# A change to a kernel

A Trainium2 kernel in raw Bass. Each change is traced through the code before it is run; then its result is given, and at the end why.

## The inputs

From the reference program:

~~~python
kernel_name = 'mk_perceiver_d1_seqx_r2_c3dde8'
~~~

The reference program's inputs, by name, type and shape:

~~~text
x: float32 [1, 512, 512]
ctx_768: float32 [1, 8192, 384]
L0_xattn_Wq: float32 [512, 512]
L0_xattn_bq: float32 [512]
L0_xattn_Wk: float32 [384, 512]
L0_xattn_bk: float32 [512]
L0_xattn_Wv: float32 [384, 512]
L0_xattn_bv: float32 [512]
L0_xattn_W1: float32 [512, 1024]
L0_xattn_b1: float32 [1024]
L0_xattn_W2: float32 [1024, 512]
L0_xattn_b2: float32 [512]
L0_attn_Wqkv: float32 [512, 1536]
L0_attn_Wout: float32 [512, 512]
L0_ffn_w_gate: float32 [1408, 512]
L0_ffn_w_up: float32 [1408, 512]
L0_ffn_w_down: float32 [512, 1408]
~~~

## The kernel

This version passes the check below. Parts that the changes do not touch are left out, as marked.

~~~python
from contextlib import ExitStack
import numpy as np
import concourse.bass as bass
from concourse import mybir
ALU = mybir.AluOpType
ACT = mybir.ActivationFunctionType
AX = mybir.AxisListType
F32 = mybir.dt.float32
F16 = mybir.dt.float16
BF16 = mybir.dt.bfloat16
U32 = mybir.dt.uint32
P = 128
T = 512
D = 512
TT = T // P
# ... lines 16 to 20 left out
HD = D // H
G = 4
# ... lines 23 to 31 left out
QB = 16
WSCALE = 256.0
PRODUCTS = ((0, 0), (0, 1), (1, 0))
SCALE = float(HD) ** -0.5
# ... lines 36 to 40 left out
S_BANKS = 3
# ... lines 42 to 47 left out
EARLY = (DK + 1) * 3 * D + DK * D + 2 * T + 3 * P
# ... lines 49 to 54 left out
        self.eng, self.sem, self.n, self.moving = eng, sem, 0, 0
# ... lines 56 to 61 left out
    def wait(self):
        self.eng.wait_ge(self.sem, self.n + self.moving)
# ... lines 64 to 66 left out
def wait(eng, sem, value):
    if not (isinstance(value, int) and value <= 0):
        eng.wait_ge(sem, value)
def constants():
    half = HD // 2
    theta = (1.0 / np.float32(10000.0) ** (np.arange(half, dtype=np.float32) / np.float32(half))).astype(np.float32)
    freqs = np.arange(T, dtype=np.float32)[None, :] * np.tile(theta, 2 * HG)[:, None]
    rot = np.zeros((P, P), np.float32)
    for h in range(HG):
        for d in range(half):
            rot[h * HD + d + half, h * HD + d] = -1.0
            rot[h * HD + d, h * HD + d + half] = 1.0
    q, k = np.arange(P)[:, None], np.arange(P)[None, :]
    return {
        "cos": np.cos(freqs).astype(np.float32),
        "sin": np.sin(freqs).astype(np.float32),
        "rot": rot,
# ... lines 84 to 88 left out
def perceiver(nc, a, out):
    with ExitStack() as whole:
# ... lines 91 to 96 left out
        k_dram = nc.dram_tensor("k_scratch", [H, 2 * HD, M], F16)
        v_dram = nc.dram_tensor("v_scratch", [H, P, M // P, HD], F32)
        o_dram = nc.dram_tensor("o_scratch", [H * HD, T], F32)
        wq_dram = [nc.dram_tensor(f"fp4_{n}", [2, P, INNER * D // P], F16) for n in ("gate", "up", "down")]
        sb = sb_in(whole)
        x = sb("x", [P, TT, D])
        ident = sb("ident", [P, P])
        identh = sb("identh", [P, P], F16)
# ... lines 105 to 128 left out
        def shifted(piece, chunk, *matrices):
# ... lines 130 to 132 left out
            for n, c in matrices:
                halves = room[:, at:at + n * c].bitcast(F16).rearrange("p (n s c) -> p n s c", n=n, s=2)
# ... lines 135 to 139 left out
        q_stack = piece([H, T], F16)
# ... lines 141 to 144 left out
        neg_max = piece([2, TT], F16)
# ... lines 146 to 148 left out
        xnT_q = piece([DK, T])
        qf = piece([G, T])
        b2 = piece([D])
        xattn = whole.enter_context(ExitStack())
        k_first = sb_in(xattn)("k_first", [P, M + CHK], F16)
# ... lines 154 to 158 left out
        pv_sum = piece([2, T])
        V_EARLY = M // P - 2 * BT
        sem = sem_in(xattn)
# ... lines 162 to 177 left out
        def layer_norm_vector(dve, chain, var_ready, sd_ready, k, xn, xn_ready, first=0, tiles=range(TT)):
# ... lines 179 to 192 left out
            for t in tiles:
                nc.vector.tensor_scalar(xn[:, t, :], x[:, t, :], mv[:, t, 0:1], r2[:, t:t + 1],
                                        ALU.subtract, ALU.mult).then_inc(xn_ready, 1)
# ... lines 196 to 204 left out
        with ExitStack() as st:
# ... lines 206 to 208 left out
            w_hi = sb("w_hi", [P, 2, CK, D], F16)
            w_lo = sb("w_lo", [P, 2, CK, D], F16)
            bq = sb("bq", [P, G])
            bk = sb("bk", [P, G])
            q_hi = sb("q_hi", [P, G, T], F16)
            q_lo = sb("q_lo", [P, G, T], F16)
            yT_hi = sb("yT_hi", [P, 2, CK, BLK], F16)
            yT_lo = sb("yT_lo", [P, 2, CK, BLK], F16)
            k_hi = sb("k_hi", [P, 2, G, BLK], F16)
            k_lo = sb("k_lo", [P, 2, G, BLK], F16)
# ... lines 219 to 228 left out
            w_out = sb("w_out", [P, 3, 2, UN], F16)
# ... lines 230 to 292 left out
            def _(sp):
# ... lines 294 to 308 left out
                def store_keys(i, u):
                    wait(sp, klo_ready, (2 * i + u + 1) * G)
                    wait(sp, khi_ready, (2 * i + u + 1) * G)
                    for at, half in enumerate((k_hi, k_lo, k_hi)):
                        sp.dma_start(k_first[at * HD:(at + 1) * HD, (2 * i + u) * BLK:(2 * i + u + 1) * BLK],
                                     half[0:HD, u, 0]).then_inc(k_out[u], 16)
# ... lines 315 to 407 left out
            def _(act):
                for w in range(2):
                    act.wait_ge(cross_in[w], 16)
                    nc.scalar.activation(w_hi[:, w], wkv[:, w], ACT.Copy, scale=WSCALE).then_inc(wsplit_hi, 1)
                    if w == 0:
                        act.wait_ge(yT_ready, 1)
                        nc.scalar.activation(yT_hi[:, 0], yT_ps[:], ACT.Copy).then_inc(yhi_ready, 1)
                act.wait_ge(bias_in, 32)
                def keys_out(i, u):
                    for g in range(G):
# ... lines 418 to 422 left out
                        nc.scalar.activation(kf[:, g % 2], k_ps[:, g % 2], ACT.Identity, bias=bk[:, g:g + 1],
                                             scale=1.0 / WSCALE).then_inc(kf_ready, 1)
                        nc.scalar.activation(k_hi[:, u, g], k_ps[:, g % 2], ACT.Identity, bias=bk[:, g:g + 1],
                                             scale=1.0 / WSCALE).then_inc(khi_ready, 1)
                def y_high(i, u):
                    wait(act, yT_ready, 2 * i + u + 2)
                    wait(act, v_ready, (2 * i + u) * BT)
                    nc.scalar.activation(yT_hi[:, 1 - u], yT_ps[:], ACT.Copy).then_inc(yhi_ready, 1)
                def values_out(i, u, tiles=range(BT)):
                    for t in tiles:
# ... lines 433 to 435 left out
                        nc.scalar.activation(v[:, u, :, t, :], v_ps[:, t % 2].rearrange("p (h d) -> p h d", d=HD),
                                             ACT.Copy, scale=1.0 / WSCALE).then_inc(vs_ready, 1)
# ... lines 438 to 445 left out
                for k in range(DK):
                    act.wait_ge(turned, k + 1)
                    nc.scalar.activation(xnT_q[:, k], v_ps[:, k % 2], ACT.Copy).then_inc(turned_out, 1)
# ... lines 449 to 463 left out
                nc.scalar.activation(q_stack[KROWS:KROWS + 1, 0, :], pre_ps[KROWS:KROWS + 1, :], ACT.Copy).then_inc(row_set, 1)
            @block.vector
            def _(dve):
                chain = Chain(dve, dve_chain)
                for w in range(2):
                    dve.wait_ge(wsplit_hi, w + 1)
                    nc.vector.scalar_tensor_tensor(out=w_lo[:, w].rearrange("p k n -> p (k n)"),
                                                   in0=wkv[:, w].rearrange("p k n -> p (k n)"), scalar=WSCALE,
                                                   in1=w_hi[:, w].rearrange("p k n -> p (k n)"),
                                                   op0=ALU.mult, op1=ALU.subtract).then_inc(wsplit_lo, 1)
                    if w == 0:
                        dve.wait_ge(yhi_ready, 1)
                        nc.vector.tensor_tensor(yT_lo[:, 0], yT_ps[:], yT_hi[:, 0], ALU.subtract).then_inc(ylo_ready, 1)
                dve.wait_ge(ident_in, 16)
                nc.vector.tensor_copy(identh[:], ident[:]).then_inc(const_ready, 1)
                def key_low(i, u, g):
# ... lines 480 to 482 left out
                    nc.vector.tensor_tensor(k_lo[:, u, g], kf[:, g % 2], k_hi[:, u, g], ALU.subtract).then_inc(klo_ready, 1)
                def y_low(i, u):
                    wait(dve, yhi_ready, 2 * i + u + 2)
                    nc.vector.tensor_tensor(yT_lo[:, 1 - u], yT_ps[:], yT_hi[:, 1 - u], ALU.subtract).then_inc(ylo_ready, 1)
# ... lines 487 to 502 left out
                def subtract(i, w):
                    wait(dve, wq_ready, 3 * i + w)
                    nc.vector.tensor_tensor(grid[:], qs[:], qr[:], ALU.subtract).then_inc(q_done, 1)
                def halves(i, w):
                    wait(dve, wq_ready, 3 * i + w + 1)
                    wait(dve, w_unit_out[w], 16 * i)
                    chain.link(nc.vector.tensor_scalar(w_out[:, w, 0], w_whole[:], WSCALE, None, ALU.mult))
                    nc.vector.scalar_tensor_tensor(out=w_out[:, w, 1], in0=w_whole[:], scalar=WSCALE, in1=w_out[:, w, 0],
                                                   op0=ALU.mult, op1=ALU.subtract).then_inc(halved, 1)
# ... lines 512 to 519 left out
                for w in range(3):
                    STEPS += [(scales, w)] + ([(halves, w - 1)] if w else []) + [(rounder, w), (add, w), (subtract, w)]
# ... lines 522 to 553 left out
                for g in range(G):
                    dve.wait_ge(qf_ready, g + 1)
                    dve.wait_ge(qhi_ready, g + 1)
                    nc.vector.tensor_tensor(q_lo[:, g], qf[:, g], q_hi[:, g], ALU.subtract).then_inc(qlo_ready, 1)
# ... lines 558 to 681 left out
        cos = piece([T])
        sin = piece([T])
        rot = piece([P])
# ... lines 685 to 689 left out
        with ExitStack() as st:
            stage = "attend_"
            sb, ps, sem = sb_in(st, stage), ps_in(st, stage), sem_in(st, stage)
            k_rest = sb("k_rest", [P, M - CHK], F16)
            prob = sb("prob", [P, PSLOTS, BT, T])
            vh_odd = sb("vh_odd", [P, M // P, HD])[:]
            vh = (vh_even, vh_odd)
            oT = sb("oT", [P, DK, T])
            oT_halves = sb("oT_halves", [P, 2, DK, T], F16)
            hT = sb("hT", [P, 2, T])
            hT_halves = k_first[:, 0:M].rearrange("p (s m t) -> p s m t", s=2, m=FM)
            piece = carve(early)
            piece([H, T], F16)
            sum_pool = piece([2, POOL_TILES * T])
            recip = sb("recip", [P, P])
            o_out = sb("o_out", [P, 2, P])
            banks = ps("banks", [P, S_BANKS + PRE_BANKS + 2, T])
            s_ps = banks[:, 0:S_BANKS]
# ... lines 708 to 773 left out
            def _(sp):
# ... lines 775 to 836 left out
                for dst, n in ((cos, "c_cos"), (sin, "c_sin"), (rot, "c_rot"), (mask, "c_mask")):
                    sp.dma_start(dst[:], a[n]).then_inc(const_in, 16)
            @block.tensor
            def _(pe):
# ... lines 841 to 865 left out
                def scores(i, s, q, t):
# ... lines 867 to 872 left out
                    for c in range(P // HD):
                        last = nc.tensor.matmul(s_ps[c * HD:(c + 1) * HD, s_bank[n], :], key_rows[:, c * HD:(c + 1) * HD],
# ... lines 875 to 898 left out
                def denominator(i, s):
# ... lines 900 to 906 left out
                    for n in range(tiles):
                        for t in range(TT):
                            last = nc.tensor.matmul(den_ps[t * HD:(t + 1) * HD, 0:P], ones[:],
                                                    sum_pool[:, s, n * T + t * P:n * T + (t + 1) * P],
# ... lines 911 to 1006 left out
            def _(act):
                def copy_row(h, bank):
                    act.wait_ge(row_ready, h + 1)
                    nc.scalar.activation(q_stack[KROWS:KROWS + 1, h, :], pre_ps[KROWS:KROWS + 1, bank, :],
                                         ACT.Copy).then_inc(row_set, 1)
                def read_pv(i, s):
# ... lines 1013 to 1015 left out
                    nc.scalar.activation(pv_sum[:, s], pv_ps[:], ACT.Copy).then_inc(pv_read, 1)
                O_HIGH_AT = (8, 10, 12)
                def head(i, s, first, last):
                    h = 2 * i + s
                    before = (i, 0) if s else (i - 1, 1)
                    for q in range(QUADS):
# ... lines 1022 to 1031 left out
                        for t in range(BT):
                            act.wait_ge(s_ready, BT * Q + t + 1)
                            nc.scalar.activation(prob[:, q % PSLOTS, t, :], s_ps[:, s_bank[BT * q + t]], ACT.Exp,
                                                 scale=SCALE).then_inc(p_ready, 1)
# ... lines 1036 to 1053 left out
                for m in range(FM):
                    act.wait_ge(h_ready, m + 1)
                    nc.scalar.activation(hT_halves[:, 0, m], banks[:, h_bank[m]], ACT.Relu, bias=b1[:, m:m + 1],
                                         scale=1.0 / WSCALE).then_inc(h_high, 1)
                    wait(act, h_low, m - 1)
                    nc.scalar.activation(hT[:, m % 2], banks[:, h_bank[m]], ACT.Relu, bias=b1[:, m:m + 1],
                                         scale=1.0 / WSCALE).then_inc(h_whole, 1)
            @block.vector
            def _(dve):
# ... lines 1063 to 1082 left out
                def split_weights(n):
# ... lines 1084 to 1088 left out
                    nc.vector.tensor_scalar(halves[:, 0], chunk, WSCALE, None, ALU.mult).then_inc(mlp_high, 1)
                    dve.wait_ge(mlp_high, n + 1)
                    nc.vector.scalar_tensor_tensor(out=halves[:, 1], in0=chunk, scalar=WSCALE, in1=halves[:, 0],
                                                   op0=ALU.mult, op1=ALU.subtract).then_inc(mlp_split, 1)
# ... lines 1093 to 1095 left out
                def sum_tiles(q):
                    sums = sum_pool[:, 1, 0:DVE_TILES * T].rearrange("p (n t) -> p n t", n=DVE_TILES)
# ... lines 1098 to 1107 left out
                def out_low(k):
                    dve.wait_ge(o_high, k + 1)
                    nc.vector.scalar_tensor_tensor(out=oT_halves[:, 1, k], in0=oT[:, k], scalar=bv[:, k:k + 1],
                                                   in1=oT_halves[:, 0, k], op0=ALU.add, op1=ALU.subtract).then_inc(o_low, 1)
                local_chunks = [(wqkv[:, k], wqkv_halves[:, k]) for k in range(DK)]
                def split_local(n):
# ... lines 1114 to 1117 left out
                    nc.vector.tensor_scalar(halves[:, 0], chunk, WSCALE, None, ALU.mult).then_inc(local_high, 1)
                    dve.wait_ge(local_high, n + 1)
                    nc.vector.scalar_tensor_tensor(out=halves[:, 1], in0=chunk, scalar=WSCALE, in1=halves[:, 0],
                                                   op0=ALU.mult, op1=ALU.subtract).then_inc(local_split, 1)
# ... lines 1122 to 1137 left out
                            if q < LAST_SUMMED:
                                sum_tiles(q)
                            if q in SPLIT_AT:
                                split_weights(SPLIT_AT.index(q))
                            if q in O_LOW_AT:
                                out_low(O_LOW_AT.index(q))
                head(0, 0, True, 2)
                head(0, 1, False, 2)
                for i in range(1, LASTPAIR):
                    head(i, 0, False, 2)
                    head(i, 1, False, 2)
                head(LASTPAIR, 0, False, 1)
                head(LASTPAIR, 1, False, 0)
                invert(LASTPAIR, 1)
                scale_out(LASTPAIR, 1, out_bank)
                split_weights(len(SPLIT_AT))
                out_low(DK - 1)
                for m in range(FM):
                    dve.wait_ge(h_whole, m + 1)
                    nc.vector.tensor_tensor(hT_halves[:, 1, m], hT[:, m % 2], hT_halves[:, 0, m], ALU.subtract).then_inc(h_low, 1)
                    if m == 0:
                        split_weights(len(SPLIT_AT) + 1)
                for t in range(TT):
                    split_local(t)
                    dve.wait_ge(y_ready, t + 1)
                    nc.vector.scalar_tensor_tensor(out=x[:, t], in0=banks[:, y_bank[t]], scalar=1.0 / WSCALE, in1=x[:, t],
                                                   op0=ALU.mult, op1=ALU.add).then_inc(y_added, 1)
                    if t < TT - 1:
                        dve.wait_ge(y_added, t + 1)
                        nc.vector.bn_stats(stats[:, t, :], x[:, t, :]).then_inc(stats_taken, 1)
                dve.wait_ge(y_added, TT)
                dve.wait_ge(stats_taken, TT - 1)
                dve.wait_ge(local_split, DK)
            @block.gpsimd
            def _(pool):
                def add_up(i, s, q):
                    Q = quad_no(i, s, q)
                    n = pool_tiles(q)
                    sums = sum_pool[:, s, 0:n * T].rearrange("p (n t) -> p n t", n=n)
                    if q:
                        pool.wait_ge(p_ready, BT * Q + n)
                    if q == 1:
                        wait(pool, den_ready, 2 * i + s - 1)
                        nc.gpsimd.tensor_tensor(sums, prob[:, 0, 0:n], prob[:, 1, 0:n],
                                                ALU.add).then_inc(pool_summed, 2)
                    elif q > 1:
                        pool.wait_ge(pool_summed, Q)
                        nc.gpsimd.tensor_tensor(sums, sums, prob[:, q % PSLOTS, 0:n],
                                                ALU.add).then_inc(pool_summed, 1)
                for s in range(2):
                    for q in range(QUADS):
                        add_up(0, s, q)
                for i in range(1, LASTPAIR):
                    for s in range(2):
                        for q in range(QUADS):
                            add_up(i, s, q)
                for q in range(QUADS):
                    add_up(LASTPAIR, 0, q)
        xattn.close()
        turned_area = sb_in(whole)("turned_area", [P, 2 * DK * INNER])
        piece = carve(turned_area)
        wT = [piece([2, DK, INNER], F16) for w in range(2)]
        wdT = carve(early)([2, IK, D], F16)
        wT_in = [sem_in(whole)(f"wT_in{w}") for w in range(3)]
        w_rows = [wq_dram[w][:].rearrange("s p (r c) -> s (p r) c", c=D) for w in range(2)]
        w_rows.append(wq_dram[2][:].rearrange("s p (r c) -> s (p r) c", c=INNER))
        piece = carve(late)
        xnT = piece([2, DK, T], F16)
        oT = piece([2, G, T], F16)
        first_xn = piece([D])
        first_n = piece([D])
        first_r = piece([D])
        first_xq = piece([D])
        first_max = piece([D // QB])
        first_scale = piece([D // QB])
        first_inv = piece([D // QB])
        first_ready = sem_in(whole)("first_ready")
        ROOT = 2.0 ** 63.5 * 0.98
        with ExitStack() as st:
            stage = "local_"
# ... lines 1218 to 1223 stand in the diff
            t_cos = piece([2, T])
            t_sin = piece([2, T])
            rotated = piece([2, T])
            r_hi = piece([2, G, T], F16)
            r_lo = piece([2, G, T], F16)
            kq_stack = sb("kq_stack", [P, 2, H, T], F16)
            v = sb("v_local", [P, TT, D])
            KW = 3 * P
            top = sb("top", [P, 2, 2 * D // P])
            total = sb("total", [P, 2, H])
            inv = sb("inv", [P, 2, H])
            pr = sb("pr", [P, 3, 2, D])
            prT = sb("prT", [P, 4, 2, D])
            s_ps = ps("sl_ps", [P, 2, 2, D])
            t_ps = ps("t_ps", [P, 2, D])
            o_ps = ps("ol_ps", [P, 2, D])
            consts = sem("consts")
            turned = sem("turned_l")
            turned_high = sem("turned_high")
            turned_out = sem("turned_out_l")
            qk_ready = sem("qk_ready")
            qk_out = sem("qk_out")
            rot_ready = sem("rot_ready")
            cos_done = sem("cos_done")
            roped = sem("roped")
            r_high = sem("r_high")
            r_low = sem("r_low")
            stacked = sem("stacked")
            v_ready = sem("v_ready_l")
            v_read = sem("v_read_l")
            s_ready = sem("s_ready_l")
            top_ready = sem("top_ready")
            p_ready = sem("p_ready_l")
            inv_ready = sem("inv_ready")
            p_scaled = sem("p_scaled")
            pT_ready = sem("pT_ready")
            pT_read = sem("pT_read")
            o_ready = sem("o_ready_l")
            o_high = sem("o_high_l")
            o_read = sem("o_read_l")
            y_ready = sem("y_ready_l")
            y_added = sem("y_added_l")
            dve_chain = sem("dve_chain_l")
            seen = [(max(0, t - WINDOW // P), min(t, WINDOW // P) + 1) for t in range(TT)]
            per_bank = [D // (nk * P) for _, nk in seen]
            units = [(t, h) for t in range(TT) for h in range(0, H, 2 * per_bank[t])]
            heads = [2 * per_bank[t] for t, _ in units]
            upto = [sum(heads[:n + 1]) for n in range(len(units))]
            groups_of = [[g for g in range(G) if h < (g + 1) * HG <= h + heads[n]] for n, (t, h) in enumerate(units)]
            closes = {n: t for n, (t, h) in enumerate(units) if h + heads[n] == H}
            def place(n, j):
                t, h = units[n]
                return j // per_bank[t], j % per_bank[t] * seen[t][1] * P
            def used(n):
                t = units[n][0]
                return per_bank[t] * seen[t][1] * P
            block = st.enter_context(nc.Block())
            @block.sync
            def _(sp):
                for kind in range(2):
                    sp.wait_ge(r_high, G * (kind + 1))
                    sp.wait_ge(r_low, G * (kind + 1))
                    for i in range(HG):
                        heads = kq_stack[:, kind].rearrange("p (g i) t -> p i g t", i=HG)
                        rows_i = slice(i * HD, (i + 1) * HD)
                        for at, half in enumerate((r_hi, r_lo, r_hi) if kind == 0 else (r_hi, r_hi, r_lo)):
                            sp.dma_start(heads[at * HD:(at + 1) * HD, i], half[rows_i, kind]).then_inc(stacked, 16)
                sp.wait_ge(stacked, 16 * 2 * 3 * HG)
                sp.wait_ge(v_ready, TT)
                for w, dst in enumerate(wT + [wdT]):
                    for half in range(2):
                        sp.dma_start(dst[:, half], w_rows[w][half], transpose=True).then_inc(wT_in[w], 16)
            @block.gpsimd
            def _(pool):
# ... lines 1298 to 1303 stand in the diff
                    nc.gpsimd.tensor_tensor(t_cos[:, m % 2], qk[:, m % 2], cos[:], ALU.mult).then_inc(cos_done, 1)
            @block.scalar
            def _(act):
                layer_norm_scalar(act, var_ready, sd_ready, 2)
                for k in range(DK):
                    act.wait_ge(turned, k + 1)
                    nc.scalar.activation(xnT[:, 0, k], s_ps[:, 1, k % 2], ACT.Copy).then_inc(turned_high, 1)
                def high(m):
                    act.wait_ge(roped, m + 1)
                    nc.scalar.activation(r_hi[:, m // G, m % G], rotated[:, m % 2], ACT.Copy,
                                         scale=(1.0, SCALE)[m // G]).then_inc(r_high, 1)
                for m in range(2 * G):
                    if m >= 2:
# ... lines 1317 to 1322 stand in the diff
                for t in range(TT):
                    act.wait_ge(v_ready, t + 1)
                    nc.scalar.activation(v[:, t], t_ps[:, t % 2], ACT.Copy, scale=1.0 / WSCALE).then_inc(v_read, 1)
                def turn_out(n):
                    t, h = units[n]
                    act.wait_ge(pT_ready, n + 1)
                    if n >= 4:
                        act.wait_ge(o_ready, sum(len(g) for g in groups_of[:n - 3]))
                    nc.scalar.activation(prT[:, n % 4, :, 0:used(n)], t_ps[:, :, 0:used(n)], ACT.Copy).then_inc(pT_read, 1)
                def exps(n):
                    t, h = units[n]
                    act.wait_ge(top_ready, n + 1)
                    wait(act, pT_ready, n - 2)
                    if h == 0 and t >= 2:
                        act.wait_ge(inv_ready, n - 1)
                    for j in range(heads[n]):
                        b, col = place(n, j)
                        w = seen[t][1] * P
                        nc.scalar.activation(pr[:, n % 3, b, col:col + w], s_ps[:, n % 2, b, col:col + w], ACT.Exp,
                                             bias=top[:, n % 2, j:j + 1],
                                             accum_out=total[:, t % 2, h + j:h + j + 1]).then_inc(p_ready, 1)
                for n in range(len(units) + 4):
                    if 2 <= n < len(units) + 2:
                        turn_out(n - 2)
                    if n < len(units):
                        exps(n)
                    if n - 4 in closes:
                        t = closes[n - 4]
                        act.wait_ge(o_ready, G * (t + 1))
                        nc.scalar.activation(oT[:, 0, :, t * P:(t + 1) * P], o_ps[:, t % 2].rearrange("p (g q) -> p g q", g=G),
                                             ACT.Copy).then_inc(o_high, 1)
            @block.vector
            def _(dve):
                chain = Chain(dve, dve_chain)
                layer_norm_vector(dve, chain, var_ready, sd_ready, 2, xn, xn_ready, first=TT - 1)
                for k in range(DK):
                    dve.wait_ge(turned, k + 1)
                    dve.wait_ge(turned_high, k + 1)
                    nc.vector.tensor_tensor(xnT[:, 1, k], s_ps[:, 1, k % 2], xnT[:, 0, k], ALU.subtract).then_inc(turned_out, 1)
                dve.wait_ge(const_in, 64)
                def low(m):
                    dve.wait_ge(r_high, m + 1)
# ... lines 1365 to 1371 stand in the diff
                    dve.wait_ge(cos_done, m + 1)
                    wait(dve, r_low, m - 1)
                    nc.vector.tensor_tensor(rotated[:, m % 2], t_cos[:, m % 2], t_sin[:, m % 2], ALU.add).then_inc(roped, 1)
                    if m >= 1:
                        low(m - 1)
                low(2 * G - 1)
                for k in range(DK):
                    wait(dve, local_split, DK + k)
                    nc.vector.tensor_scalar(wout_halves[:, k, 0], wout[:, k], WSCALE, None, ALU.mult).then_inc(local_high, 1)
                    dve.wait_ge(local_high, DK + k + 1)
                    nc.vector.scalar_tensor_tensor(out=wout_halves[:, k, 1], in0=wout[:, k], scalar=WSCALE,
                                                   in1=wout_halves[:, k, 0], op0=ALU.mult,
                                                   op1=ALU.subtract).then_inc(local_split, 1)
                def maxima(n):
                    t, h = units[n]
                    dve.wait_ge(s_ready, n + 1)
                    if n >= 2:
                        dve.wait_ge(p_ready, upto[n - 2])
                    nc.vector.tensor_reduce(top[:, n % 2, 0:heads[n]].rearrange("p (b j) -> p b j", b=2),
                                            s_ps[:, n % 2, :, 0:used(n)].rearrange("p b (j w) -> p b j w", j=per_bank[t]),
                                            AX.X, ALU.max, negate=True).then_inc(top_ready, 1)
                def normalise(n):
                    t, h = units[n]
                    dve.wait_ge(p_ready, upto[n])
                    if n >= 1:
                        dve.wait_ge(p_scaled, upto[n - 1])
                    nc.vector.reciprocal(inv[:, t % 2, h:h + heads[n]], total[:, t % 2, h:h + heads[n]]).then_inc(inv_ready, 1)
                    dve.wait_ge(inv_ready, n + 1)
                    for j in range(heads[n]):
                        b, col = place(n, j)
                        w = seen[t][1] * P
                        nc.vector.tensor_scalar(pr[:, n % 3, b, col:col + w], pr[:, n % 3, b, col:col + w],
                                                inv[:, t % 2, h + j:h + j + 1], None, ALU.mult).then_inc(p_scaled, 1)
                def out_low(t):
                    dve.wait_ge(o_high, t + 1)
                    tokens = slice(t * P, (t + 1) * P)
                    nc.vector.tensor_tensor(oT[:, 1, :, tokens], o_ps[:, t % 2].rearrange("p (g q) -> p g q", g=G),
                                            oT[:, 0, :, tokens], ALU.subtract).then_inc(o_read, 1)
                def add(t):
                    dve.wait_ge(y_ready, t + 1)
                    nc.vector.scalar_tensor_tensor(out=x[:, t], in0=o_ps[:, t % 2], scalar=1.0 / WSCALE, in1=x[:, t],
                                                   op0=ALU.mult, op1=ALU.add).then_inc(y_added, 1)
                    if 0 < t < TT - 1:
                        dve.wait_ge(y_added, t + 1)
                        chain(nc.vector.bn_stats(stats[:, t, :], x[:, t, :]))
                def first_tile():
                    def blocks(ap):
                        return ap.rearrange("p (b e) -> p b e", e=QB)
                    def each(scales):
                        return scales.unsqueeze(2).to_broadcast([P, D // QB, QB])
                    one = slice(0, 1)
                    dve.wait_ge(y_added, 1)
                    chain.link(nc.vector.bn_stats(stats[:, 0, :], x[:, 0, :]))
                    yield
                    chain.link(nc.vector.bn_aggr(mv[:, 0, :], stats[:, 0, :]))
                    chain.link(nc.vector.tensor_scalar(ve[:, one], mv[:, 0, 1:2], EPS, None, ALU.add))
                    yield
                    chain.link(nc.vector.tensor_scalar(r0[:, one].bitcast(U32), ve[:, one].bitcast(U32), 1, None,
                                                       ALU.logical_shift_right))
                    chain.link(nc.vector.tensor_scalar(r1[:, one], r0[:, one], ROOT, None, ALU.mult))
                    yield
                    chain.link(nc.vector.reciprocal(r2[:, one], r1[:, one]))
                    for _ in range(3):
                        yield
                        chain.link(nc.vector.tensor_tensor(r1[:, one], r2[:, one], r2[:, one], ALU.mult))
                        chain.link(nc.vector.tensor_tensor(r0[:, one], r1[:, one], ve[:, one], ALU.mult))
                        yield
                        chain.link(nc.vector.tensor_scalar(r1[:, one], r0[:, one], -0.5, 1.5, ALU.mult, ALU.add))
                        chain.link(nc.vector.tensor_tensor(r2[:, one], r2[:, one], r1[:, one], ALU.mult))
                    yield
                    chain.link(nc.vector.tensor_scalar(first_xn[:], x[:, 0, :], mv[:, 0, 0:1], r2[:, one], ALU.subtract,
                                                       ALU.mult))
                    yield
                    chain.link(nc.vector.tensor_reduce(first_max[:], blocks(first_xn[:]), AX.X, ALU.max,
                                                       apply_absolute_value=True))
                    yield
                    chain.link(nc.vector.tensor_scalar(first_scale[:], first_max[:], 1.0 / 6.0, 1e-12, ALU.mult, ALU.max))
                    chain.link(nc.vector.reciprocal(first_inv[:], first_scale[:]))
                    yield
                    chain.link(nc.vector.tensor_scalar(first_inv[:], first_inv[:], BELOW, None, ALU.mult))
                    chain.link(nc.vector.tensor_tensor(blocks(first_n[:]), blocks(first_xn[:]), each(first_inv[:]), ALU.mult))
                    yield
                    chain.link(nc.vector.tensor_scalar(first_r[:].bitcast(U32), first_n[:].bitcast(U32), EXPONENT, None,
                                                       ALU.bitwise_and))
                    yield
                    chain.link(nc.vector.tensor_scalar(first_r[:], first_r[:], 1.0, ROUND, ALU.max, ALU.mult))
                    yield
                    chain.link(nc.vector.tensor_tensor(first_n[:], first_n[:], first_r[:], ALU.add))
                    yield
                    chain.link(nc.vector.tensor_tensor(first_n[:], first_n[:], first_r[:], ALU.subtract))
                    yield
                    nc.vector.tensor_tensor(blocks(first_xq[:]), blocks(first_n[:]), each(first_scale[:]),
                                            ALU.mult).then_inc(first_ready, 1)
                preparing = None
                for n in range(len(units) + 6):
                    if n < len(units):
                        maxima(n)
                    if 1 <= n <= len(units):
                        normalise(n - 1)
                    if n - 4 in closes:
                        out_low(closes[n - 4])
                    if n - 6 in closes:
                        add(closes[n - 6])
                        if closes[n - 6] == 0:
                            preparing = first_tile()
                    elif preparing is not None:
                        next(preparing, None)
                for _ in preparing:
                    pass
                dve.wait_ge(first_ready, 1)
                dve.wait_ge(y_added, TT)
            @block.tensor
            def _(pe):
                keep_busy(t_ps[:, 0], 16)
                pe.wait_ge(xn_ready, 2 * TT)
                for k in range(DK):
                    wait(pe, turned_out, k - 1)
                    for t in range(TT):
                        last = nc.tensor.transpose(s_ps[:, 1, k % 2, t * P:(t + 1) * P], xn[:, t, k * P:(k + 1) * P],
                                                   ident[:])
                    last.then_inc(turned, 1)
# ... lines 1493 to 1503 stand in the diff
                            last = nc.tensor.matmul(s_ps[:, 0, m % 2], wqkv_halves[:, k, sw, cols], xnT[:, sx, k],
                                                    start=k == 0 and p == 0, stop=k == DK - 1 and p == 2)
                    last.then_inc(qk_ready, 1)
                    if m >= 1:
                        rotate(m - 1)
                rotate(2 * G - 1)
                for t in range(TT):
                    wait(pe, v_read, t - 1)
                    for k in range(DK):
                        for p, (sx, sw) in enumerate(PRODUCTS):
                            last = nc.tensor.matmul(t_ps[:, t % 2], xnT[:, sx, k, t * P:(t + 1) * P],
                                                    wqkv_halves[:, k, sw, 2 * D:3 * D],
                                                    start=k == 0 and p == 0, stop=k == DK - 1 and p == 2)
                    last.then_inc(v_ready, 1)
                keep_busy(o_ps[:, 0], 16)
# ... lines 1519 to 1525 stand in the diff
                    if n >= 2:
                        pe.wait_ge(p_ready, upto[n - 2])
                    for j in range(heads[n]):
                        b, col = place(n, j)
                        nc.tensor.matmul(s_ps[:, n % 2, b, col:col + nk * P], kq_stack[0:KROWS, 1, h + j, t * P:(t + 1) * P],
                                         kq_stack[0:KROWS, 0, h + j, k0 * P:(k0 + nk) * P], start=True, stop=False)
                        if t >= WINDOW // P:
                            nc.tensor.matmul(s_ps[:, n % 2, b, col:col + P], identb[:], maskb[:, P:2 * P], start=False,
                                             stop=False)
                        last = nc.tensor.matmul(s_ps[:, n % 2, b, col + (nk - 1) * P:col + nk * P], identb[:], maskb[:, 0:P],
                                                start=False, stop=True)
                    last.then_inc(s_ready, 1)
                def turn(n):
                    t, h = units[n]
                    pe.wait_ge(p_scaled, upto[n])
                    wait(pe, pT_read, n)
                    for b in range(2):
                        for col in range(0, used(n), P):
                            last = nc.tensor.transpose(t_ps[:, b, col:col + P], pr[:, n % 3, b, col:col + P], ident[:])
                    last.then_inc(pT_ready, 1)
                def values(n):
                    t, h = units[n]
                    k0, nk = seen[t]
                    pe.wait_ge(pT_read, n + 1)
                    wait(pe, y_added, t - 1)
                    for g in groups_of[n]:
                        for k in range(nk):
                            for i in range(HG):
                                head = g * HG + i
                                m = n - (h - head + heads[n] - 1) // heads[n]
                                b, col = place(m, head - units[m][1])
                                last = nc.tensor.matmul(o_ps[i * HD:(i + 1) * HD, t % 2, g * P:(g + 1) * P],
                                                        v[:, k0 + k, head * HD:(head + 1) * HD],
                                                        prT[:, m % 4, b, col + k * P:col + (k + 1) * P],
                                                        start=k == 0, stop=k == nk - 1)
                        last.then_inc(o_ready, 1)
                def back(t):
                    pe.wait_ge(o_read, t + 1)
                    if t == 0:
                        pe.wait_ge(local_split, 2 * DK)
                    for k in range(DK):
                        for p, (so, sw) in enumerate(PRODUCTS):
                            last = nc.tensor.matmul(o_ps[:, t % 2], oT[:, so, k, t * P:(t + 1) * P], wout_halves[:, k, sw],
                                                    start=k == 0 and p == 0, stop=k == DK - 1 and p == 2)
                    last.then_inc(y_ready, 1)
                for n in range(len(units) + 6):
                    if n < len(units):
                        local_scores(n)
                    if 0 <= n - 2 < len(units):
                        turn(n - 2)
                    if 0 <= n - 3 < len(units):
                        values(n - 3)
                    if n - 5 in closes:
                        back(closes[n - 5])
        with ExitStack() as st:
            stage = "ffn_"
            sb, ps, sem = sb_in(st, stage), ps_in(st, stage), sem_in(st, stage)
            xn = sb("xn_f", [P, D * TT])
            xq = sb("xq", [P, D * TT])
            xqT = sb("xqT", [P, 2, DK, T], F16)
            hT = sb("hqT", [P, 2, 2, IK, P], F16)
            whole_T = sb("whole_T", [P, 2, D])
            h = sb("h", [P, 512])
            x0_low = sem("x0_low")
            hq = sb("hq", [P, 2, INNER])
            gate = sb("gate", [P, 2, 512])
            NQ = 512
            amax = sb("amax_f", [P, NQ // QB])
            qscale = sb("qscale_f", [P, 2, NQ // QB])
            qinv = sb("qinv_f", [P, NQ // QB])
            qn = sb("qn_f", [P, 2, NQ])
            qr = sb("qr_f", [P, 2, NQ])
            w_ps = ps("w_ps", [P, 2, D])
            g_ps = ps("g_ps", [P, 2, D])
            u_ps = ps("u_ps", [P, 2, D])
            y_ps = ps("yf_ps", [P, 2, D])
            w_turned = sem("w_turned")
            w_out = sem("w_out_f")
            high_out = sem("high_out")
            low_out = sem("low_out")
# ... lines 1606 to 1631 left out
            STEP = 2.0 ** 22
# ... lines 1633 to 1642 left out
            def _(pool):
                for n, turn in enumerate(turns):
# ... lines 1645 to 1649 left out
                    nc.gpsimd.tensor_tensor(dst[1], like(dst[1], whole_T[:, n % 2, 0:width]), dst[0],
                                            ALU.subtract).then_inc(low_out, 1)
# ... lines 1652 to 1658 left out
            def _(act):
                def magnitude(*block):
# ... lines 1661 to 1663 left out
                    nc.scalar.activation(qr[:, n % 2, 0:width], qn[:, n % 2, 0:width], ACT.Abs,
                                         scale=STEP).then_inc(qr_ready, 1)
                def copy_out(*turn):
# ... lines 1667 to 1673 left out
                    nc.scalar.activation(dst[0], like(dst[0], w_ps[:, n % 2, 0:width]), ACT.Copy).then_inc(high_out, 1)
                    if n == 0:
                        return
                    nc.scalar.activation(whole_T[:, split % 2, 0:width], w_ps[:, n % 2, 0:width],
                                         ACT.Copy).then_inc(w_out, 1)
                def silu(t, c):
# ... lines 1680 to 1682 left out
                    nc.scalar.activation(gate[:, n % 2, 0:w], g_ps[:, n % 2, 0:w], ACT.Silu,
                                         scale=1.0 / WSCALE).then_inc(silu_ready, 1)
# ... lines 1685 to 1699 left out
            def _(dve):
# ... lines 1701 to 1705 left out
                def to_steps(k, src, n):
                    nb, scale = n // QB, qscale[:, k % 2, 0:n // QB]
                    chain.link(nc.vector.tensor_reduce(amax[:, 0:nb], blocks(src), AX.X, ALU.max, apply_absolute_value=True))
                    chain.link(nc.vector.tensor_scalar(scale, amax[:, 0:nb], 1.0 / 6.0, 1e-12, ALU.mult, ALU.max))
                    chain.link(nc.vector.reciprocal(qinv[:, 0:nb], scale))
# ... lines 1711 to 1713 left out
                def to_grid(k, dst, n, ready):
                    steps, value = qr[:, k % 2, 0:n], qn[:, k % 2, 0:n]
                    dve.wait_ge(qr_ready, k + 1)
                    chain.link(nc.vector.scalar_tensor_tensor(out=value, in0=steps, scalar=ROUND, in1=value, op0=ALU.max,
                                                              op1=ALU.subtract))
                    nc.vector.scalar_tensor_tensor(out=value, in0=steps, scalar=ROUND, in1=value, op0=ALU.max,
                                                   op1=ALU.subtract).then_inc(qr_read, 1)
# ... lines 1721 to 1725 left out
                nc.vector.tensor_tensor(high[1], like(high[1], w_ps[:, 0, 0:width]), high[0], ALU.subtract).then_inc(x0_low, 1)
                xn_t = xn[:].rearrange("p (t d) -> p t d", t=TT)
                layer_norm_vector(dve, chain, var_ready, sd_ready, 3, xn_t, xn_ready, first=TT - 1, tiles=range(1, TT))
                def first_part(*block):
# ... lines 1730 to 1737 left out
                    nc.vector.scalar_tensor_tensor(out=h[:, 0:width], in0=u_ps[:, n % 2, 0:width], scalar=1.0 / WSCALE,
# ... lines 1739 to 1751 left out
                def add_out(t):
                    dve.wait_ge(y_ready, t + 1)
                    nc.vector.scalar_tensor_tensor(out=x[:, t], in0=y_ps[:, t % 2], scalar=1.0 / WSCALE, in1=x[:, t],
# ... lines 1755 to 1829 left out
def kernel(**inputs):
# ... lines 1831 to 1842 left out
    out = nc.dram_tensor("out_0_dram", (1, T, D), _mybir.dt.float32, kind="ExternalOutput").ap()
# ... lines 1844 to 1846 left out
~~~

## The check

Each version is built for the chip and then run in the instruction-level simulator with its race detector on. The run must end, and the outputs must be finite and agree with the reference within bounds. A version can fail by a data race, a semaphore race, a deadlock, NaN or inf, wrong values, a read of memory that it has not written, or a refusal by the build. The simulator fills memory that was never written with NaN and refuses most reads of bytes that still belong to an earlier tile.

## Change 1, to the kernel above

~~~diff
--- before.py
+++ after.py
@@ -1218,6 +1218,10 @@
             sb, ps, sem = sb_in(st, stage), ps_in(st, stage), sem_in(st, stage)
             maskb = sb("maskb", [P, 2 * P], BF16)
             identb = sb("identb", [P, P], BF16)
+            roth = sb("roth", [P, P], F16)
+            qk_halves = sb("qk_halves", [P, 2, 2, T], F16)
+            qk_high = sem("qk_high")
+            qk_low = sem("qk_low")
             piece = carve(turned_area)
             xn = piece([TT, D])
             qk = piece([2, T])
@@ -1298,6 +1302,7 @@
                 pool.wait_ge(const_in, 64)
                 nc.gpsimd.tensor_copy(maskb[:], mask[:]).then_inc(consts, 1)
                 nc.gpsimd.tensor_copy(identb[:], ident[:]).then_inc(consts, 1)
+                nc.gpsimd.tensor_copy(roth[:], rot[:]).then_inc(consts, 1)
                 for m in range(2 * G):
                     pool.wait_ge(qk_out, m + 1)
                     wait(pool, roped, m - 1)
@@ -1317,6 +1322,9 @@
                         high(m - 2)
                     act.wait_ge(qk_ready, m + 1)
                     wait(act, roped, m - 1)
+                    wait(act, rot_ready, m - 1)
+                    nc.scalar.activation(qk_halves[:, m % 2, 0], s_ps[:, 0, m % 2], ACT.Copy,
+                                         scale=1.0 / WSCALE).then_inc(qk_high, 1)
                     nc.scalar.activation(qk[:, m % 2], s_ps[:, 0, m % 2], ACT.Copy, scale=1.0 / WSCALE).then_inc(qk_out, 1)
                 high(2 * G - 2)
                 high(2 * G - 1)
@@ -1365,7 +1373,16 @@
                     nc.vector.scalar_tensor_tensor(out=r_lo[:, m // G, m % G], in0=rotated[:, m % 2],
                                                    scalar=(1.0, SCALE)[m // G], in1=r_hi[:, m // G, m % G],
                                                    op0=ALU.mult, op1=ALU.subtract).then_inc(r_low, 1)
+                def qk_lower(m):
+                    dve.wait_ge(qk_high, m + 1)
+                    dve.wait_ge(qk_out, m + 1)
+                    nc.vector.scalar_tensor_tensor(out=qk_halves[:, m % 2, 1], in0=s_ps[:, 0, m % 2], scalar=1.0 / WSCALE,
+                                                   in1=qk_halves[:, m % 2, 0], op0=ALU.mult, op1=ALU.subtract).then_inc(qk_low, 1)
+                qk_lower(0)
                 for m in range(2 * G):
+                    if m + 1 < 2 * G:
+                        wait(dve, rot_ready, m)
+                        qk_lower(m + 1)
                     dve.wait_ge(rot_ready, m + 1)
                     wait(dve, roped, m - 1)
                     chain.link(nc.vector.tensor_tensor(t_sin[:, m % 2], s_ps[:, 1, m % 2], sin[:], ALU.mult))
@@ -1493,11 +1510,17 @@
                 pe.wait_ge(turned_out, DK)
                 pe.wait_ge(const_in, 64)
                 def rotate(m):
-                    pe.wait_ge(qk_out, m + 1)
+                    pe.wait_ge(qk_low, m + 1)
+                    if m == 0:
+                        pe.wait_ge(consts, 3)
                     wait(pe, roped, m - 1)
-                    nc.tensor.matmul(s_ps[:, 1, m % 2], rot[:], qk[:, m % 2], start=True, stop=True).then_inc(rot_ready, 1)
+                    for half in range(2):
+                        last = nc.tensor.matmul(s_ps[:, 1, m % 2], roth[:], qk_halves[:, m % 2, half], start=half == 0,
+                                                stop=half == 1)
+                    last.then_inc(rot_ready, 1)
                 for m in range(2 * G):
                     wait(pe, qk_out, m - 1)
+                    wait(pe, qk_low, m - 1)
                     cols = slice((m + G) % (2 * G) * P, ((m + G) % (2 * G) + 1) * P)
                     for k in range(DK):
                         for p, (sx, sw) in enumerate(PRODUCTS):
@@ -1519,7 +1542,7 @@
                 pe.wait_ge(v_read, TT)
                 pe.wait_ge(roped, 2 * G)
                 pe.wait_ge(stacked, 16 * 2 * 3 * HG)
-                pe.wait_ge(consts, 2)
+                pe.wait_ge(consts, 3)
                 def local_scores(n):
                     t, h = units[n]
                     k0, nk = seen[t]
~~~

### Trace

1. Hunks in order.
   - Allocations: `roth` [P,P] F16 (256 bytes per partition), `qk_halves` [P,2,2,T] F16 (4096 bytes), semaphores `qk_high` and `qk_low`.
   - Pool: a third copy, `rot` to `roth`, incrementing `consts`.
   - ACT: a wait on `rot_ready`, then an F16 activation from `s_ps[:, 0, m % 2]` to half 0.
   - DVE: `qk_lower` writes half 1. It is called for 0 first and then one trip ahead.
   - PE: `rotate` waits on `qk_low` and `consts`, and issues two F16 matmuls. The group loop gains a `qk_low` wait.
   - PE: the later `consts` wait goes from 2 to 3.

2. Operand legality. The ACT reads fp32 PSUM and writes F16 SBUF. `qk_lower` has `in0` in PSUM and `in1`, `out` in SBUF, so only one tensor input is in PSUM. The rotation has stationary [128,128] F16 and moving [128,512] F16, with an output of 512 fp32, exactly one bank. The Pool copy touches SBUF only: `rot` is `piece([P])` of `early`. Each operand is allowed.

3. Is `roth` written before its first read? Pool passes `pool.wait_ge(const_in, 64)`, all four constant DMAs, before copying. Three increments of `consts` exist and all come from Pool. `rotate(0)` waits for 3, the full total, so no partial set of copies can meet it. Later rotations follow on the same queue. The mask matmuls also wait for 3, and three increments reach that value.

4. PSUM banks `s_ps[:, 0, 0]` and `s_ps[:, 0, 1]`. Could ACT and DVE read one bank together, which the Trainium skill's PSUM page treats as a collision even for two reads?
   - For m=0 ACT issues the F16 activation (`qk_high`=1), then the fp32 copy (`qk_out`=1). `qk_lower(0)` waits for both to be 1, so ACT has finished with bank 0.
   - While DVE reads bank 0, ACT's m=1 work reads bank 1.
   - ACT returns to bank 0 at m=2 only after `qk_ready`≥3. Group 2 on PE waits for `qk_out`≥1 and `qk_low`≥1, so DVE's read is complete.
   - At m=7, PE waits for both at 6, which covers m=5, the previous user of bank 1.
   The three engines take turns.

5. Rotation banks `s_ps[:, 1, m % 2]`. `rotate(m)` keeps `wait(pe, roped, m - 1)`; for m=2 that is `roped`≥1. The DVE add for m=0 consumed `t_sin`, whose production read bank 0. How `chain` orders that pair is in left-out lines, and `qk_lower` does not use `chain` or its semaphore. The first write is preceded by `pe.wait_ge(turned_out, DK)`, so the transposes' readers are finished. The pair of matmuls uses start on half 0 and stop on half 1. No other group enters that bank between them, since they are adjacent on the PE queue. `rot_ready` rises once per pair, on the later matmul.

6. Slot reuse in `qk_halves`.
   - Half 0, slot 0, at m=2: its old readers are `qk_lower(0)` and `rotate(0)`. ACT waits for `rot_ready`≥1, meaning `rotate(0)` completed; that rotation had waited for `qk_low`≥1. Both readers are covered.
   - Half 1, slot 0: `qk_lower(2)` is issued in DVE trip m=1 after `wait(dve, rot_ready, 1)`, again `rotate(0)`.
   - Last case: `qk_lower(7)` in trip 6 waits for `rot_ready`≥6, so `rotate(5)` is finished. ACT m=7 waits for the same 6.
   - New data: `rotate(m)` waits for `qk_low`≥m+1. `qk_lower(m)` waited for `qk_high`≥m+1, hence half 0 is present too.

7. Did `qk` lose an ordering? PE no longer reads it. Pool is its remaining reader and waits for `qk_out`≥m+1. ACT overwrites a slot after `roped`≥m-1. That add waited for `cos_done`≥m-1, so Pool's old read is complete.

8. Does running one trip ahead on DVE make a cycle?
   - PE: group 0, group 1, `rotate(0)`. ACT m=0 and m=1 need only those groups, since their `roped` and `rot_ready` bounds are nonpositive. DVE runs `qk_lower(0)`, then `qk_lower(1)` with `qk_out`=2. `rotate(0)` starts on `qk_low`=1, and DVE reaches `roped`=1.
   - PE group 2 needs `qk_out`≥1 and `qk_low`≥1. ACT m=2 runs `high(0)` on `roped`≥1, then needs `qk_ready`≥3 and `rot_ready`≥1. DVE trip 1 gets `qk_lower(2)`. `rotate(1)` had `qk_low`=2. DVE then reaches `roped`=2, and `low(0)` has `r_high`=1.
   - Trip 4: DVE wants `qk_lower(5)`, which needs ACT m=5: `high(3)` with `roped`≥4, already made in trip 3; `qk_ready`≥6 from PE group 5; `rot_ready`≥4 from `rotate(3)`. `rotate(3)` sits before group 5 and needs `qk_low`≥4 and `roped`≥2, both available. Nothing needs `roped`=5.
   - Trip 7 skips the look-ahead. `rotate(7)` after PE's loop needs `qk_low`=8 from DVE trip 6 and `roped`≥6. DVE receives `rot_ready`=8 and makes `roped`=8, after which ACT's last `high` call runs.
   The cycle suspected here does not form.

9. Later owners. `local_scores` writes `s_ps[:, 0]`, which DVE newly reads. PE has already waited for `qk_low`≥8 in `rotate(7)`, so that reader is complete. The sync DMAs into `wT` and `wdT` may overwrite carved `qk` and `rot`. They come after all `stacked`, hence all rotations, hence `consts`=3. `roth` and `qk_halves` have allocations of their own, outside those carved areas.

10. Values. The old product used fp32 `rot` and `qk`. `rot` contains only 0 and ±1, exact in F16. The low half is `s_ps/WSCALE - half0` with the same scale as the high half, so the sum carries about twice F16's significand bits. Both halves go through one fp32 accumulation. For projections of layer-normalised data, F16 overflow seems unlikely. The low half of tiny entries is bounded by F16's absolute spacing, a small absolute error. The result is later split into `r_hi` and `r_lo` anyway. No sign or index changes: `roth` keeps the orientation of `rot`.

11. Space and semaphore counts. Growth is 4352 bytes of SBUF and two semaphores. The persistent pieces and their sizes are partly left out, so no total can be formed. The large attention allocations (`k_first` and the attend stage's buffers) are released before this stage, which makes some room plausible. The three PSUM tensors are unchanged: 4+2+2 = 8 banks.

12. Weighing. No certain fault appears on the printed lines. The riskiest new access is DVE's read of `s_ps[:, 0, m % 2]` beside ACT and PE. It is closed by `dve.wait_ge(qk_out, m + 1)` on one side and `wait(pe, qk_low, m - 1)` on the other. The slot reuse is closed by the two `rot_ready` waits. Remaining doubt lies in the unseen SBUF total and in F16 tolerance. The forecast is that the version passes.

Verdict before the run: it passes the check (chance of passing: 88 in 100).

### Result

The version passed the check. It also gave the right result on a Trainium2 chip.

## Why change 1 passed

A near version failed with a data race:

~~~text
PsumBankConflict: PSUM bank conflict (core 0): DVE READ(local_sl_ps) and the earlier Activation READ(local_sl_ps) both use PSUM bank 0, partitions 0-31, and nothing orders them: the earlier instruction is Activation instruction #1307 and engine DVE is only synchronized with Activation instructions through #1306.
Prior Instruction I-23575 : ACT Activation out=[dt.float32@turned_area_set+2048:[[11264, 128], [1, 512]]] in=[dt.float32@local_sl_ps_set:[[2048, 128], [1, 512]], 0, 0.00390625, 0] func=ActivationFunctionType.Copy  update:S[local_qk_out]++1
[cut]
~~~

From that version to this one:

~~~diff
--- before.py
+++ after.py
@@ -1376,4 +1376,5 @@
                 def qk_lower(m):
                     dve.wait_ge(qk_high, m + 1)
+                    dve.wait_ge(qk_out, m + 1)
                     nc.vector.scalar_tensor_tensor(out=qk_halves[:, m % 2, 1], in0=s_ps[:, 0, m % 2], scalar=1.0 / WSCALE,
                                                    in1=qk_halves[:, m % 2, 0], op0=ALU.mult, op1=ALU.subtract).then_inc(qk_low, 1)
~~~

The weak place is bank 0 of `local_sl_ps`, that is `s_ps[:, 0, 0]`. ACT now reads it twice for m=0: the F16 copy increments `qk_high`, then the fp32 copy increments `qk_out`. `qk_lower(0)` reads the same bank on DVE.

The near version lacked `dve.wait_ge(qk_out, m + 1)`. DVE was then released by `qk_high`=1 alone. The message names the earlier read as Activation #1307, I-23575, with scale 0.00390625 = 1/256, fp32 output in `turned_area` and `update:S[local_qk_out]++1`. That is the second ACT read. DVE was ordered only through #1306, likely the F16 copy. The DVE instruction is cut from the message and is likely `qk_lower(0)`.

The rule is in the message and in the Trainium skill's page "PSUM — Partial Sum Buffer": two engines on one bank and quadrant must be ordered, reads included. The added wait supplies that order. On the other side, PE's `wait(pe, qk_low, m - 1)` keeps group m off the bank until DVE's read for m-2 is done; ACT's read for m needs `qk_ready` from that group. At m=2 this means `qk_low`≥1 first. PE has in fact already waited for that value in `rotate(m - 2)`, which stands before group m on its queue, so the printed wait repeats an order that is already there. Removing it is not run. The chip run separately gave the right result.

The trace in hindsight. The forecast was right. Step 4 decided it: it asked whether ACT and DVE read one bank together and closed that with both waits, the exact line the near version lacked. Step 5 left the `chain` ordering to omitted lines. Step 11 guessed that space was plausible without a total (4352 bytes of growth and eight PSUM banks recount correctly), and step 10 judged F16 range and precision as unlikely to harm. The pass settles that the build found space and that the values stay within the check's bounds for the tested inputs. It also shows that no deadlock arose, as step 8 traced.

To carry over. When a change adds a second engine's read of a PSUM bank that another engine reads in several instructions, check that it waits for the last of those reads, not only for the one that produces its other operand.
